# A change to a kernel

A Trainium2 kernel in raw Bass for eight cores. Each change is traced through the code before it is run; then its result is given, and at the end why.

## The inputs

From the reference program:

~~~python
kernel_name = 'mk_seq_postln_d1_jaxref_2048_860b9f'
def setup_inputs(seed: int = 0):
    np.random.seed(seed)
    _w = jnp.asarray
    def _L0_attn_setup():
        import jax, jax.numpy as jnp
        import numpy as np
        D_INNER = 2048
        D_STATE = 16
        DT_RANK = 128
        BATCH = 2
        SEQLEN = 2048
        key = jax.random.key(seed)
        ks = jax.random.split(key, 5)
        x = jax.random.normal(ks[0], (BATCH, SEQLEN, D_INNER), dtype=jnp.float32)
        x_proj_w = jax.random.normal(ks[1], (DT_RANK + 2 * D_STATE, D_INNER), dtype=jnp.float32) * (1.0 / np.sqrt(D_INNER))
        dt_proj_w = jax.random.normal(ks[2], (D_INNER, DT_RANK), dtype=jnp.float32) * (1.0 / np.sqrt(DT_RANK))
        dt_proj_b = jax.random.normal(ks[3], (D_INNER,), dtype=jnp.float32) * 0.1
        a_init = jnp.broadcast_to(jnp.arange(1, D_STATE + 1, dtype=jnp.float32)[None, :], (D_INNER, D_STATE))
        A_log = jnp.log(a_init)
        D_param = jnp.ones((D_INNER,), dtype=jnp.float32)
        return {'x': x, 'x_proj_w': x_proj_w, 'dt_proj_w': dt_proj_w, 'dt_proj_b': dt_proj_b, 'A_log': A_log, 'D_param': D_param}
    _L0_attn_in = _L0_attn_setup()
    def _L0_ffn_setup():
        import jax, jax.numpy as jnp
        import numpy as np
        EPS = 1e-07
        CURVATURE = 1.0
        MAX_NORM_RATIO = 0.99
        B, L, N, K = (4, 2048, 2048, 2048)
        def _ternary_init(key, n, k):
            rand = jax.random.normal(key, (n, k), dtype=jnp.float32)
            threshold = 0.5 * jnp.mean(jnp.abs(rand))
            return jnp.where(rand > threshold, 1.0, jnp.where(rand < -threshold, -1.0, 0.0)).astype(jnp.float32)
        key = jax.random.key(seed)
        kx, kw = jax.random.split(key)
        x = jax.random.normal(kx, (B, L, N), dtype=jnp.float32)
        weight = _ternary_init(kw, N, K)
        scale = jnp.full((K,), 1.0 / np.sqrt(N), dtype=jnp.float32)
        return {'x': x, 'weight': weight, 'scale': scale}
    _L0_ffn_in = _L0_ffn_setup()
    _d = {
        "L0_attn_x": _L0_attn_in["x"],
        "L0_attn_x_proj_w": _L0_attn_in["x_proj_w"],
        "L0_attn_dt_proj_w": _L0_attn_in["dt_proj_w"],
        "L0_attn_dt_proj_b": _L0_attn_in["dt_proj_b"],
        "L0_attn_A_log": _L0_attn_in["A_log"],
        "L0_attn_D_param": _L0_attn_in["D_param"],
        "L0_ffn_weight": _L0_ffn_in["weight"],
        "L0_ffn_scale": _L0_ffn_in["scale"],
    }
    _x0 = _d["L0_attn_x"]
    _d["L0_attn_x"] = jax.random.normal(jax.random.fold_in(jax.random.key(seed), 1), (8, 2048, 2048), dtype=_x0.dtype)
    del _x0
    return _d
~~~

## The kernel

This version passes the check below. Parts that the changes do not touch are left out, as marked.

~~~python
import numpy as np
import ml_dtypes
import concourse.bass as bass
import concourse.mybir as mybir
from concourse.bass_utils import run_bass_kernel_spmd
from contextlib import ExitStack
F32 = mybir.dt.float32
BF16 = mybir.dt.bfloat16
AF = mybir.ActivationFunctionType
ALU = mybir.AluOpType
L = 2048
DM = 2048
NST = 16
TL = 512
NCH = L // TL
NDT = DM // 128
NKT = 16
NTB = TL // 128
NP = NST // 2
STEPS = NDT * NP
NK = NCH * STEPS
NJ = NCH * NDT
# ... lines 23 to 25 left out
RD = 1.0 / DM
SEMS = (
    "const_in", "xpw_in", "dtw_in", "wc0", "wc1", "xq0", "xq1", "xq2",
    "xq3", "bct_in",
    "bc_scr", "ut0", "ut1", "ut2", "rt_in", "et0", "et1", "w0", "w1",
    "out_st", "memsets",
    "crep0", "crep2", "crep4", "crep6", "crep7", "ht0", "ht1", "ht2",
    "yt_mm", "bc_mm", "du_mm", "dpre_mm", "b_mm", "y_mm", "d_mm", "mean_mm",
# ... lines 34 to 46 stand in the diff
LAST = NCH - 1
S_MEAN = 10
S_MROW = 18
S_FFN = 13
S_RT = 13
S_SRR = (48, 52, 56, 60)
# ... lines 53 to 60 stand in the diff
S_BC = 90
S_DU = 106
S_XQ = (20, 30, 44, 74)
# ... lines 64 to 69 left out
P_STEP = 3
NR = 26
NG = 5
# ... lines 73 to 85 stand in the diff
    if tb is None:
        return base + ROWS.index(name) + 1
    return base + len(ROWS) + tb * len(PER_TB) + PER_TB.index(name) + 1
def n_last(name):
    return ROWS_LAST.index(name) + 1
# ... lines 91 to 94 left out
def r2_at(k, after):
    for c in range(LAST):
        for tb in range(NTB):
            if (c + 1) * STEPS + S_R2[tb] + after == k:
                return c, tb
    return None
# ... lines 101 to 104 left out
    return next(st for st in range(STEPS) if ffn_at(st) >= 17 * (kt + 1))
def partial_tiles():
    tiles = []
    for kt in range(NKT):
        st = P_FFN + sum(tiles) // P_STEP
        tiles.append(min((st - 16) // NP + 1, NDT - 2))
    return tiles
PART = partial_tiles()
def part_at(st):
# ... lines 114 to 123 stand in the diff
    return ("u_h", j + 1) if j < 2 else ("u", j - 1)
def gth(k):
    j, p = divmod(k, NP)
    return j * len(GP) + GP.index(p) + 1
class K:
    def build(s):
# ... lines 130 to 142 left out
        s.out_d = dr("out", [L, DM], F32, kind="ExternalOutput").ap()
        s.wbf_d = dr("wbf", [NKT, 128, NDT, 128], BF16, kind="Internal").ap()
        s.bcscr_d = dr("bcscr", [NP, 2 * TL], BF16, kind="Internal").ap()
        with ExitStack() as ctx:
            def sb(name, shape, dt):
                return ctx.enter_context(nc.sbuf_tensor(name, shape, dt))
# ... lines 149 to 156 left out
            s.eye_b = sb("eye_b", [128, 128], BF16)
            s.avg_b = sb("avg_b", [128, 128], BF16)
            s.sel_b = sb("sel_b", [128, 1], BF16)
            s.cw_scl = sb("cw_scl", [128, 1], F32)
            s.state = sb("state", [128, NDT, NST], BF16)
# ... lines 162 to 169 stand in the diff
            s.x_b = sb("x_b", [128, 24, TL], BF16)
            s.du_b = sb("du_b", [128, TL], BF16)
            s.bc32 = sb("bc32", [32, TL], BF16)
            s.bcT = sb("bcT", [128, NTB, 32], BF16)
            s.delta = sb("delta", [128, 3, TL], BF16)
            s.u_b = sb("u_b", [128, 2, TL], BF16)
            s.uT = sb("uT", [128, 3, NTB, 128], BF16)
            s.diagB = sb("diagB", [128, NP, NTB, 2, 128], BF16)
# ... lines 178 to 183 left out
            s.r_b = sb("r_b", [128, NR, TL], BF16)
            s.rT = sb("rT", [128, NTB, DM], BF16)
            s.w_sl = sb("w_sl", [128, 2, NDT, 128], BF16)
            s.e_k = sb("e_k", [128, 2, TL], BF16)
            s.eT = sb("eT", [128, NTB, DM], BF16)
            s.r2_b = sb("r2_b", [128, DM], F32)
            late_a = s.diagB[:].rearrange("p k b n t -> p (k b n t)"
                                          ).bitcast(F32)
# ... lines 192 to 198 stand in the diff
            s.ps_y = pb[:, 0:512]
# ... lines 200 to 206 stand in the diff
            s.sem = {nm: ctx.enter_context(nc.semaphore(nm)) for nm in SEMS}
            block = ctx.enter_context(nc.Block())
            block.sync(s.sync_program)
# ... lines 210 to 216 left out
    def part(s, kt):
        if kt == 15:
            return s.u_b[:].rearrange("p s t -> p (s t)").bitcast(F32)
        if kt in (9, 10):
            f = s.c_xpw[:].rearrange("p d r -> p (d r)").bitcast(F32)
            return f[:, (kt - 9) * TL:(kt - 8) * TL]
        if kt in (12, 13):
            f = s.c_dtw[:].bitcast(F32)
            return f[:, (kt - 12) * TL:(kt - 11) * TL]
        q = s.part_x(kt)
        return s.x_b[:, q:q + 2, :].rearrange("p s t -> p (s t)").bitcast(F32)
# ... lines 228 to 238 stand in the diff
        return s.C_rep[:, kt % NG, kt // NG % 2, :]
    def t(s, name):
        names = ("mean", "srr", "see", "r2sum", "r2sq", "lnq", "rq", "nmr",
                 "nm", "mm", "bq", "m2", "var", "ve", "epse", "lnve", "rs2",
                 "v2r", "v2", "lv", "v", "w", "num", "a", "d", "ld", "rd",
                 "f1", "o", "om", "lo", "ro", "f2", "ff", "srd", "w1",
                 "nm0", "sb", "ffe", "ffs", "mean2", "two", "arg", "c1")
        return s.tok[:, names.index(name), :]
    def sync_program(s, e):
        S = s.sem
# ... lines 249 to 257 left out
        for k in range(NK):
# ... lines 259 to 278 left out
            if c + 1 < NCH and st - (STEPS - 1) in GP:
                s.sync_crep(e, c + 1, st - (STEPS - 1))
            if 1 <= c < NCH and st + 1 in GP:
                s.sync_crep(e, c, st + 1)
            for g in range(NKT):
                if k == S_SUM - 4 + SUM_GAP * g:
# ... lines 285 to 316 stand in the diff
                e.wait_ge(S["e_ev"], n + 1)
                if kt == 0 and c > 0:
                    e.wait_ge(S["sq"], c * NTB)
                e.dma_start_transpose(
                    out=s.eT[:, :, kt * 128:(kt + 1) * 128],
                    in_=s.e_k[:, n % 2, :]
                ).then_inc(S["et1" if n % 2 else "et0"], 16)
    def sync_et_last(s, e, kt):
        S = s.sem
# ... lines 326 to 342 stand in the diff
        S = s.sem
        k = j * NP + TP[w]
# ... lines 345 to 352 left out
        S = s.sem
# ... lines 354 to 365 left out
    def sync_crep(s, e, c, p):
        S = s.sem
        if p == 0:
            e.wait_ge(S["bc_scr"], (c + 1) * 16)
        if c > 0:
            e.wait_ge(S["cmul"], gth(c * STEPS - NP + p))
# ... lines 372 to 375 left out
    def sync_ut(s, e, j):
        S = s.sem
        e.wait_ge(S[tile_u(j)[0]], tile_u(j)[1])
        if j >= 3:
            e.wait_ge(S["b_mm"], (j - 2) * NP)
# ... lines 381 to 387 stand in the diff
            e.wait_ge(S["r2"], c * NTB)
        e.dma_start_transpose(
            out=s.rT[:, :, i * 128:(i + 1) * 128],
            in_=s.r_b[:, (c * NDT + i) % NR, :]).then_inc(S["rt_in"], 16)
    def load_w(s, e, g):
        S = s.sem
# ... lines 394 to 398 left out
        if g >= NCH * NKT + 2:
            e.wait_ge(S["part_mm"], g - NCH * NKT - 1)
        elif g >= 2:
            e.wait_ge(S["ffn_mm"], g - 1)
        e.dma_start(out=s.w_sl[:, g % 2, 0:n, :],
                    in_=s.wbf_d[g % NKT, :, 0:n, :]
# ... lines 405 to 421 stand in the diff
        for q in range(4):
            s.gpsimd_x(e, 0, q)
# ... lines 424 to 428 left out
        for k in range(NK):
# ... lines 430 to 455 left out
            hit = r2_at(k, 5)
            if hit and hit[0] == LAST - 1:
                s.gpsimd_norm(e, hit[1])
# ... lines 459 to 466 stand in the diff
            e.wait_ge(S["d_mm"], (c * 4 + q - 6) * 4 + 4)
        j = c * NDT + q * 4
        xin = s.xT_d.rearrange("(dt p) l -> p dt l", p=128)[
            :, q * 4:q * 4 + 4, c * TL:(c + 1) * TL]
        e.dma_start(out=s.x_b[:, j % 24:j % 24 + 4, :], in_=xin
                    ).then_inc(S["xq%d" % q], 16)
    def tile_u(s, e, j, done):
        S = s.sem
# ... lines 475 to 480 left out
        e.tensor_tensor(s.u_b[:, j % 2, :], s.delta[:, j % 3, :],
                        s.x_slot(j), ALU.mult).then_inc(done, 1)
    def gpsimd_carry(s, e, j):
        S = s.sem
        e.wait_ge(S["a0"], j - NDT + 1)
        e.wait_ge(S["st_ev"], (j - NDT) * 2 + 2)
        if j - NDT >= 3:
            e.wait_ge(S["b_mm"], (j - 2) * NP)
# ... lines 489 to 493 left out
        S = s.sem
# ... lines 495 to 505 left out
    def diag_b(s, e, c, p, done):
        S = s.sem
        e.wait_ge(S["bct_in"], (c + 1) * 16)
        if c > 0:
            e.wait_ge(S["b_mm"], c * STEPS - NP + p + 1)
# ... lines 511 to 517 left out
        S = s.sem
# ... lines 519 to 527 left out
    def token_values(s, e, c, st):
        S = s.sem
        row = S["row"]
        t = s.t
        tt, ts = e.tensor_tensor, e.tensor_scalar
# ... lines 533 to 545 left out
        if st == S_V2:
            e.wait_ge(S["see"], (c + 1) * NTB)
            e.wait_ge(S["arow"], n_arow(c, "rs2"))
            tt(t("v2r"), t("see"), t("rs2"), ALU.mult).then_inc(row, 1)
# ... lines 550 to 552 left out
        if st == S_V2 + 2:
            e.wait_ge(S["arow"], n_arow(c, "w"))
            ts(t("num"), t("w"), -1.0, 1.0, ALU.mult, ALU.add
               ).then_inc(row, 1)
            ts(t("a"), t("v"), EPS_F, None, ALU.add).then_inc(row, 1)
            ts(t("w1"), t("w"), 1.0, None, ALU.add).then_inc(row, 1)
            after("w1")
            tt(t("d"), t("w1"), t("a"), ALU.mult).then_inc(row, 1)
        if st == S_V2 + 4:
            e.wait_ge(S["arow"], n_arow(c, "rd"))
            tt(t("f1"), t("num"), t("rd"), ALU.mult).then_inc(row, 1)
            after("f1")
            tt(t("o"), t("f1"), t("v"), ALU.mult).then_inc(row, 1)
            after("o")
            ts(t("om"), t("o"), EPS_F, None, ALU.max).then_inc(row, 1)
        if st == S_V2 + 6:
            e.wait_ge(S["arow"], n_arow(c, "ro"))
# ... lines 570 to 572 left out
            tt(t("ff"), t("f1"), t("f2"), ALU.mult).then_inc(row, 1)
    def token_mean(s, e, c, tb):
        row = s.sem["row"]
        t = s.t
        tt = e.tensor_tensor
        col = slice(tb, tb + 1)
# ... lines 579 to 581 left out
        e.wait_ge(row, n_row(c, "mm", tb))
        tt(t("bq")[:, col], t("epse")[:, col], t("mm")[:, col],
           ALU.subtract).then_inc(row, 1)
    def gpsimd_r2(s, e, c, tb):
        S = s.sem
        t = s.t
        row = S["row"]
# ... lines 589 to 595 stand in the diff
        e.tensor_scalar(t("nm0")[:, col], t("r2sum")[:, col], -RD, None,
                        ALU.mult).then_inc(row, 1)
        e.wait_ge(row, n_row(c, "nm0", tb))
        e.tensor_tensor(t("nm")[:, col], t("nm0")[:, col],
                        t("mean")[:, col], ALU.subtract).then_inc(row, 1)
        s.token_mean(e, c, tb)
    def gpsimd_norm(s, e, tb):
        S = s.sem
        t = s.t
        col = slice(tb, tb + 1)
        e.wait_ge(S["nmr"], n_a2(LAST - 1, tb))
# ... lines 607 to 627 stand in the diff
        for dt in range(NDT):
            if dt % 4 == 0:
# ... lines 630 to 633 left out
        e.wait_ge(S["du_ev"], 1)
        s.dpre_mm(e, 0, s.ps_f(1))
# ... lines 636 to 642 stand in the diff
            j, p = divmod(k, NP)
            if p == 0 and 2 <= j + 2 < NJ:
                s.tensor_dpre(e, j + 2)
            if 0 <= k + 1 < NK:
# ... lines 647 to 672 left out
    def tensor_dpre(s, e, j):
        S = s.sem
# ... lines 675 to 678 left out
        if dt == 3 and c > 0:
            e.wait_ge(S["mrow_ev"], c)
# ... lines 681 to 686 left out
        S = s.sem
# ... lines 688 to 701 left out
    def tensor_yt(s, e, k):
        S = s.sem
# ... lines 704 to 710 left out
        for tb in range(NTB):
            for n in range(2):
                mm = e.matmul(s.ps_y[:, tb * 128:(tb + 1) * 128],
# ... lines 714 to 717 left out
    def tensor_b(s, e, k):
        S = s.sem
# ... lines 720 to 730 left out
        for tb in range(NTB):
            for n in range(2):
                mm = e.matmul(
# ... lines 734 to 736 left out
            if tb == 0 and c > 0:
                if p == 0:
                    e.wait_ge(S["carry"], j - NDT + 1)
                e.matmul(s.ps_b[:, k % 2, 1, 0:1], s.eye_b[:],
                         s.carry[:, j % 3, p:p + 1], start=False, stop=True,
                         skip_group_check=True)
        mm.then_inc(S["b_mm"], 1)
    def tensor_misc(s, e, k, c, st):
        S = s.sem
# ... lines 746 to 770 left out
    def tensor_ffn(s, e, k, c, st):
        S = s.sem
        if c == 0 and st >= S_SUM and (st - S_SUM) % SUM_GAP == 0:
            g = (st - S_SUM) // SUM_GAP
            if g < NKT:
# ... lines 776 to 778 left out
                for dt in range(NDT):
                    mm = e.matmul(s.ps_f(g)[:, 0:128], s.avg_b[:],
# ... lines 781 to 806 left out
    def mrow_mm(s, e):
        for tb in range(NTB):
            e.matmul(s.ps_m[:, tb:tb + 1],
                     s.mean_b[:, tb * 128:(tb + 1) * 128],
                     s.sel_b[:, 0:1], start=True, stop=True,
                     skip_group_check=True).then_inc(s.sem["mrow_mm"], 1)
    def tensor_part(s, e, st):
        S = s.sem
        for m in range(part_at(st), part_at(st + 1)):
# ... lines 816 to 818 left out
            if i == 0:
                if kt < 2:
                    e.wait_ge(S["e_ev"], LAST * NKT - 1 + kt)
                else:
                    e.wait_ge(S["part_ev"], kt - 1)
                e.wait_ge(S["w1" if g % 2 else "w0"], (g // 2 + 1) * 16)
            if i == PART[kt] - 1:
                e.wait_ge(S["r_ev"], LAST * NDT + i + 1)
            mm = e.matmul(s.ps_f(kt), s.w_sl[:, g % 2, i, :],
                          s.r_b[:, (LAST * NDT + i) % NR, :],
                          start=(i == 0), stop=(i == PART[kt] - 1))
            if i == PART[kt] - 1:
                mm.then_inc(S["part_mm"], 1)
    def tensor_mean_last(s, e, dt):
        S = s.sem
        if dt == 0:
            e.wait_ge(S["sp_exp"], NJ)
        e.wait_ge(S["r_ev"], LAST * NDT + dt + 1)
# ... lines 837 to 839 left out
    def tensor_rest(s, e):
        S = s.sem
# ... lines 842 to 845 left out
        e.wait_ge(S["mean_ev"], NCH)
        s.ffn_mean(e, 0)
        s.ffn_mean(e, 1)
        s.mrow_mm(e)
        e.wait_ge(S["scan"], NK)
# ... lines 851 to 866 stand in the diff
            if kt < 2:
# ... lines 868 to 876 stand in the diff
        e.matmul(s.ps_late(kt), s.cw[:, kt, :], s.mean_b[:], start=False,
                 stop=True).then_inc(s.sem["ffn_mm"], 1)
    def scalar_program(s, e):
        S = s.sem
# ... lines 881 to 888 left out
        s.scalar_sp_exp(e, 0, s.ps_f(1))
        s.scalar_sp_ln(e, 0)
# ... lines 891 to 897 stand in the diff
            c, st = divmod(k, STEPS)
            j, p = divmod(k, NP)
            if k + 2 < NK:
                s.scalar_dae(e, k + 2)
            if p == 1 and j + 2 < NJ:
# ... lines 903 to 919 left out
            if c == 0 and st >= S_SUM + 2 and (st - S_SUM - 2) % SUM_GAP == 0:
                g = (st - S_SUM - 2) // SUM_GAP
                if g < NKT:
                    e.wait_ge(S["ffn_mm"], g + 1)
                    act(s.cw[:, g, :], s.ps_f(g)[:, 0:128], AF.Copy,
                        scale=s.cw_scl[:, 0:1]).then_inc(S["chi_ev"], 1)
# ... lines 926 to 932 left out
    def scalar_last(s, e):
        S = s.sem
        act = e.activation
        t = s.t
# ... lines 937 to 960 stand in the diff
        act(t("lv"), t("v2"), AF.Ln).then_inc(S["arow_l"], 1)
        after("lv")
        act(t("v"), t("lv"), AF.Exp, scale=0.5).then_inc(S["arow_l"], 1)
        after("v")
        act(t("w"), t("v"), AF.Exp, scale=-2.0).then_inc(S["arow_l"], 1)
        e.wait_ge(S["row_t"], n_last("arg"))
        act(t("lnq"), t("arg"), AF.Ln).then_inc(S["arow_l"], 1)
# ... lines 968 to 975 stand in the diff
        if c > 0:
            e.wait_ge(S["bct_in"], c * 16)
# ... lines 978 to 980 left out
        S = s.sem
# ... lines 982 to 989 left out
        S = s.sem
# ... lines 991 to 993 left out
    def scalar_dae(s, e, k):
        S = s.sem
# ... lines 996 to 1001 left out
        e.activation(s.dae_x[:, k % 3, 0, :], s.delta[:, j % 3, :], AF.Exp,
                     scale=s.c_A[:, n:n + 1])
# ... lines 1004 to 1007 left out
        S = s.sem
# ... lines 1009 to 1022 left out
        S = s.sem
# ... lines 1024 to 1029 left out
    def scalar_r(s, e, j):
        S = s.sem
        e.wait_ge(S["d_mm"], j + 1)
        if j >= NR:
            old = (j - NR) // NDT
            e.wait_ge(S["ffn_mm"], (old + 2) * NKT)
            e.wait_ge(S["rt_in"], (old + 1) * NDT * 16)
        e.activation(s.r_b[:, j % NR, :], s.ps_y, AF.Copy
                     ).then_inc(S["r_ev"], 1)
    def scalar_part(s, e, kt):
        S = s.sem
        e.wait_ge(S["part_mm"], kt + 1)
        if kt < 4:
            e.wait_ge(S["d_mm"], LAST * NDT)
        elif kt in (9, 10):
            e.wait_ge(S["du_mm"], NCH * NDT)
            e.wait_ge(S["bc_mm"], NCH * NDT)
        elif kt in (12, 13):
            e.wait_ge(S["dpre_mm"], NJ)
        elif kt == 15:
            e.wait_ge(S["ut%d" % ((NJ - 2) % 3)], ((NJ - 2) // 3 + 1) * 16)
            e.wait_ge(S["ut%d" % ((NJ - 1) % 3)], ((NJ - 1) // 3 + 1) * 16)
        else:
            e.wait_ge(S["d_mm"], LAST * NDT + s.part_x(kt) + 2)
        e.activation(s.part(kt), s.ps_f(kt), AF.Copy,
                     scale=s.c_scl[:, kt:kt + 1]).then_inc(S["part_ev"], 1)
    def scalar_mean(s, e, c):
        S = s.sem
        e.wait_ge(S["mean_mm"], (c + 1) * NDT)
        e.wait_ge(S["ffn_mm"], (c + 1) * NKT)
        e.activation(s.mean_b[:], s.ps_m, AF.Copy).then_inc(S["mhi_ev"], 1)
    def scalar_mrow(s, e, c):
        S = s.sem
        e.wait_ge(S["mrow_mm"], (c + 1) * NTB)
        if c > 0:
            e.wait_ge(S["row"], n_row(c - 1, "var"))
        e.activation(s.t("mean"), s.ps_m[:, 0:NTB], AF.Copy
                     ).then_inc(S["mrow_ev"], 1)
    def scalar_srr(s, e, c, tb):
        S = s.sem
        if tb == 0:
            e.wait_ge(S["rt_in"], (c + 1) * NDT * 16)
            if c > 0:
                e.wait_ge(S["out_st"], c * NTB * 16)
                e.wait_ge(S["row"], n_row(c - 1, "var"))
        else:
            e.wait_ge(S["srr"], c * NTB + tb)
        e.activation(s.r2_b[:], s.rT[:, tb, :], AF.Square,
                     accum_out=s.t("srr")[:, tb:tb + 1]).then_inc(S["srr"], 1)
    def scalar_tokens(s, e, c, st):
        S = s.sem
        act = e.activation
        t = s.t
        def after(name):
            e.wait_ge(S["arow"], n_arow(c, name))
        def after_row(name, tb=None):
# ... lines 1086 to 1090 left out
        for kt in range(NKT):
            if st == kt_done(kt):
                n = c * NKT + kt
                e.wait_ge(S["ffn_mm"], n + NKT + 1)
                if n >= 2:
                    e.wait_ge(S["et1" if n % 2 else "et0"], n // 2 * 16)
                act(s.e_k[:, n % 2, :], s.ps_f(n), AF.Copy,
                    scale=s.c_scl[:, kt:kt + 1]).then_inc(S["e_ev"], 1)
        for tb in range(NTB):
            col = slice(tb, tb + 1)
# ... lines 1101 to 1103 left out
            if st == S_SEE[tb]:
                if tb == 0:
                    e.wait_ge(S["et0"], (c + 1) * NKT // 2 * 16)
                    e.wait_ge(S["et1"], (c + 1) * NKT // 2 * 16)
                    e.wait_ge(S["srr"], (c + 1) * NTB)
                else:
                    e.wait_ge(S["see"], n)
                act(s.r2_b[:], s.eT[:, tb, :], AF.Square,
                    accum_out=t("see")[:, col]).then_inc(S["see"], 1)
        if st == S_VAR + 1:
            after_row("ve")
            act(t("lnve"), t("ve"), AF.Ln).then_inc(S["arow"], 1)
            after("lnve")
            act(t("rs2"), t("lnve"), AF.Exp, scale=-1.0
                ).then_inc(S["arow"], 1)
# ... lines 1119 to 1135 left out
    def scalar_r2(s, e, k):
        S = s.sem
        act = e.activation
        t = s.t
        def after_row(c, name, tb=None):
            e.wait_ge(S["row"], n_row(c, name, tb))
        hit = r2_at(k, 0)
        if hit:
            c, tb = hit
            after_row(c, "ff")
            act(s.eT[:, tb, :], s.eT[:, tb, :], AF.Copy,
                scale=t("ff")[:, tb:tb + 1],
                accum_out=t("r2sum")[:, tb:tb + 1]).then_inc(S["fe"], 1)
        if r2_at(k, 3):
            s.scalar_r2sq(e, *r2_at(k, 3))
        if r2_at(k, 4):
            c, tb = r2_at(k, 4)
            col = slice(tb, tb + 1)
            n = n_a2(c, tb)
            after_row(c, "bq", tb)
            e.wait_ge(S["sq"], n)
            act(t("lnq")[:, col], t("r2sq")[:, col], AF.Ln, scale=RD,
                bias=t("bq")[:, col]).then_inc(S["lnq"], 1)
            e.wait_ge(S["lnq"], n)
            act(t("rq")[:, col], t("lnq")[:, col], AF.Exp, scale=-0.5
                ).then_inc(S["rq"], 1)
            e.wait_ge(S["rq"], n)
            act(t("nmr")[:, col], t("nm")[:, col], AF.Copy,
                scale=t("rq")[:, col]).then_inc(S["nmr"], 1)
        hit = r2_at(k, 5)
        if hit and hit[0] < LAST - 1:
            c, tb = hit
            col = slice(tb, tb + 1)
            e.wait_ge(S["nmr"], n_a2(c, tb))
            act(s.r2_b[:], s.r2_b[:], AF.Identity,
                scale=t("rq")[:, col], bias=t("nmr")[:, col]
                ).then_inc(S["o_ev"], 1)
    def scalar_r2sq(s, e, c, tb):
        S = s.sem
        e.wait_ge(S["r2"], c * NTB + tb + 1)
        e.activation(s.eT[:, tb, :], s.r2_b[:], AF.Square,
                     accum_out=s.t("r2sq")[:, tb:tb + 1]
                     ).then_inc(S["sq"], 1)
    def vector_program(s, e):
# ... lines 1180 to 1188 stand in the diff
            e.memset(s.cw_scl[q:q + 1, :], -float(DM)
                     ).then_inc(S["memsets"], 1)
        e.wait_ge(S["a_exp"], 1)
# ... lines 1192 to 1218 left out
        S = s.sem
# ... lines 1220 to 1223 left out
    def vector_last(s, e):
        S = s.sem
        s.vector_mean(e, NCH)
        for kt in range(NKT):
            e.wait_ge(S["ffn_mm"], NCH * NKT + kt + 1)
            e.wait_ge(S["part_ev"], kt + 1)
            e.scalar_tensor_tensor(
                s.e_last(kt), s.ps_late(kt), s.c_scl[:, kt:kt + 1],
# ... lines 1232 to 1267 stand in the diff
        row = S["row_t"]
        e.wait_ge(S["mrow_ev"], NCH)
        e.tensor_tensor(t("m2"), t("mean"), t("mean"), ALU.mult
                        ).then_inc(row, 1)
        e.wait_ge(S["srr"], NCH * NTB)
        e.tensor_scalar(t("srd"), t("srr"), RD, None, ALU.mult
                        ).then_inc(row, 1)
        e.wait_ge(row, n_last("srd"))
        e.tensor_tensor(t("var"), t("srd"), t("m2"), ALU.subtract
                        ).then_inc(row, 1)
        e.wait_ge(row, n_last("var"))
        e.tensor_scalar(t("ve"), t("var"), EPS_LN, None, ALU.add
                        ).then_inc(row, 1)
        e.wait_ge(row, n_last("ve"))
        e.tensor_scalar(t("epse"), t("ve"), EPS_LN, None, ALU.mult
                        ).then_inc(row, 1)
        e.reciprocal(t("rs2"), t("ve")).then_inc(row, 1)
        e.wait_ge(row, n_last("epse"))
        e.tensor_tensor(t("sb"), t("srd"), t("epse"), ALU.add
                        ).then_inc(row, 1)
    def last_scale(s, e):
        S = s.sem
# ... lines 1290 to 1302 stand in the diff
        ts(t("num"), t("w"), -1.0, 1.0, ALU.mult, ALU.add).then_inc(row, 1)
        ts(t("a"), t("v"), EPS_F, None, ALU.add).then_inc(row, 1)
        e.wait_ge(row, n_last("a"))
        e.scalar_tensor_tensor(t("d"), t("w"), 1.0, t("a"), ALU.add,
                               ALU.mult).then_inc(row, 1)
        e.wait_ge(row, n_last("d"))
        e.reciprocal(t("rd"), t("d")).then_inc(row, 1)
        e.wait_ge(row, n_last("rd"))
        tt(t("f1"), t("num"), t("rd"), ALU.mult).then_inc(row, 1)
        e.wait_ge(row, n_last("f1"))
        tt(t("o"), t("f1"), t("v"), ALU.mult).then_inc(row, 1)
        e.wait_ge(row, n_last("o"))
        ts(t("om"), t("o"), EPS_F, None, ALU.max).then_inc(row, 1)
        e.wait_ge(row, n_last("om"))
        e.reciprocal(t("ro"), t("om")).then_inc(row, 1)
        e.wait_ge(row, n_last("ro"))
        ts(t("f2"), t("ro"), MAXN, 1.0, ALU.mult, ALU.min).then_inc(row, 1)
        e.wait_ge(row, n_last("f2"))
        tt(t("ff"), t("f1"), t("f2"), ALU.mult).then_inc(row, 1)
    def last_norm(s, e):
        S = s.sem
# ... lines 1324 to 1351 stand in the diff
        j, p = divmod(k, NP)
        if p % 4 == 0 and j > 0:
            e.wait_ge(S["st_ev"], min(j - 1, NJ - NDT - 1) * 2 + p // 4 + 1)
        if k >= NP and p in TP:
            e.wait_ge(S["ht%d" % TP.index(p)], j * 16)
# ... lines 1357 to 1359 left out
        e.wait_ge(S["b_mm"], k + 1)
# ... lines 1361 to 1364 left out
        e.tensor_tensor_scan(
# ... lines 1366 to 1368 left out
            init, ALU.mult, ALU.add).then_inc(S["scan"], 1)
# ... lines 1370 to 1405 left out
~~~

## The check

Each version is built for the chip and then run in the instruction-level simulator with its race detector on. The run must end, and the outputs must be finite and agree with the reference within bounds. A version can fail by a data race, a semaphore race, a deadlock, NaN or inf, wrong values, a read of memory that it has not written, or a refusal by the build. The simulator fills memory that was never written with NaN and refuses most reads of bytes that still belong to an earlier tile.

## Change 1, to the kernel above

~~~diff
--- before.py
+++ after.py
@@ -34,13 +34,13 @@
     "mrow_mm", "ffn_mm",
     "a_exp", "d1_add", "d0", "a0", "carry", "zero_col", "bc_ev", "du_ev", "sp_exp", "sp_ln", "dae", "st_ev",
     "r_ev", "mhi_ev", "mean_ev", "mrow_ev", "chi_ev", "cw_ev", "e_ev", "srr", "see",
-    "arow", "fe", "sq", "lnq", "rq", "se_mm", "sq_l", "arow_l", "t_a", "t_p",
-    "nmr", "o_ev", "o_ev_v", "cr_l",
+    "arow", "fe", "sq", "lnq", "rq", "sq_l", "arow_l",
+    "nmr", "o_ev", "o_ev_l",
     "a_neg", "diag_d", "diag_h", "diag", "diag_c", "scan", "row", "row_t", "r2",
     "cmul", "u_h", "u",
-    "part_mm", "part_ev", "wr0", "wr1", "wp0", "wp1", "wp2", "wp3",
-    "el0", "el1", "el2", "e_ev_v", "o_ev_p",
-)
+    "part_mm", "part_ev", "wr0", "wr1", "st_mm",
+    "et_l", "out_p", "x_l", "s_ev", "e_ev_v", "o_ev_p",
+) + tuple("wl%d" % kt for kt in range(2, 16))
 TP = (1, 3, 5)
 GP = (0, 2, 4, 6, 7)
 NTP = len(TP)
@@ -53,8 +53,9 @@
 S_VAR = 62
 S_SEE = (71, 74, 77, 80)
 S_V2 = 82
-RT_LAST = (120, 121, 121, 123, 123, 125, 125, 127, 127, 127, 127, 127, 128,
-           128, 129, 136)
+RT_LAST = (120, 121, 121, 123, 123, 125, 125)
+RT_SP = (7, 8, 9, 10)
+RT_ACT = (11, 12, 13)
 S_WR = 100
 S_R2 = (89, 98, 107, 116)
 FFN_STEP = 5
@@ -73,13 +74,11 @@
 ROWS = ("m2", "srd", "var", "ve", "epse", "v2r", "v2", "num", "a", "w1", "d",
         "f1", "o", "om", "f2", "ff")
 PER_TB = ("nm0", "nm", "mm", "bq")
-ROWS_LAST = ("m2", "srd", "var", "ve", "epse", "rs2", "sb", "sums", "v2r",
-             "v2", "num", "a", "d", "rd", "f1", "o", "om", "ro", "f2", "ff",
-             "ffe", "ffs", "mean2", "two", "mm", "q1", "q", "arg", "nmr",
-             "c1")
+ROWS_LAST = ("m2", "srd", "var", "ve", "epse", "rs2", "sb", "v2r", "v2",
+             "num", "a", "d", "rd", "f1", "o", "om", "ro", "f2", "ff", "ffe",
+             "ffs", "mean2", "two", "mm", "q1", "q", "arg", "nmr")
 AROWS_LAST = ("lv", "v", "w", "lnq", "rq")
-PIECES = ((0, 8), (8, 13), (13, 16))
-NPC = len(PIECES)
+ST_LAG = 2
 AROWS = ("lnve", "rs2", "lv", "v", "w", "ld", "rd", "lo", "ro")
 def n_row(c, name, tb=None):
     base = c * (len(ROWS) + NTB * len(PER_TB))
@@ -114,10 +113,8 @@
     return min(max(P_STEP * (st - P_FFN), 0), sum(PART))
 def part_done(kt):
     return P_FFN - (-sum(PART[:kt + 1]) // P_STEP)
-def rest_in(kt):
-    if kt < 2:
-        return "wr%d" % kt, 16
-    return "wp%d" % (kt % 4), (kt + 2) // 4 * 16
+def rest_at(kt):
+    return sum(NDT - PART[q] for q in range(4, kt))
 def mean_last(dt):
     return max(107 + dt, NP * dt + 17)
 def tile_u(j):
@@ -162,8 +159,7 @@
             s.cw = sb("cw", [128, NKT, 128], BF16)
             s.mean_b = sb("mean_b", [128, TL], BF16)
             s.tok = sb("tok", [128, 44, NTB], F32)
-            s.acc = sb("acc", [128, 2, NTB, NPC], F32)
-            s.sums = sb("sums", [128, 2, NTB], F32)
+            s.zero_b = sb("zero_b", [128, 3 * NTB], BF16)
             s.d0_f = sb("d0_f", [128, 1], F32)
             s.a0_f = sb("a0_f", [128, NP], F32)
             s.carry = sb("carry", [128, 3, NP], BF16)
@@ -192,7 +188,7 @@
             late_b = s.h[:].rearrange("p k n t -> p (k n t)").bitcast(F32)
             s.r2_late = (s.r2_b[:], late_a[:, 0:DM], late_a[:, DM:2 * DM],
                          late_b[:, 0:DM])
-            s.junk_late = late_b[:, DM:2 * DM]
+            s.prod = s.h[:, 4:8, :, :].rearrange("p k n t -> p (k n) t")
             pa = ctx.enter_context(nc.psum_tensor("pa", [128, 2048], F32))
             pb = ctx.enter_context(nc.psum_tensor("pb", [128, 2048], F32))
             s.ps_b = pa[:].rearrange("p (k n t) -> p k n t", k=2, n=2)
@@ -200,7 +196,7 @@
             s.ps_late = lambda kt: (
                 pb[:, 512 + kt % 6 * 512:1024 + kt % 6 * 512] if kt % 6 < 2
                 else pa[:, (kt % 6 - 2) * 512:(kt % 6 - 1) * 512])
-            s.ps_se = pb[:, 0:NTB]
+            s.ps_st = pb[:, 0:3 * NTB]
             s.ps_f = lambda g: pb[:, 512 + g % 2 * 512:1024 + g % 2 * 512]
             s.ps_m = pb[:, 1536:2048]
             s.ps_bc = pb[0:32, 1536:2048]
@@ -228,11 +224,26 @@
     def part_x(s, kt):
         return {0: 16, 1: 18, 2: 20, 3: 22, 4: 0, 5: 2, 6: 4, 7: 6, 8: 8,
                 11: 10, 14: 12}[kt]
-    def w_rest(s, kt):
-        if kt % 4 >= 2:
-            return s.w_sl[:, kt % 2, :, :]
-        q = 12 + 4 * (kt % 4)
-        return s.r_b[:, q:q + 4, :].rearrange("p s (d k) -> p (s d) k", k=128)
+    def w_rest(s, kt, dt):
+        if kt >= 4:
+            q = (rest_at(kt) + dt - PART[kt]) * 128
+            return s.diagB[:].rearrange("p k b n t -> p (k b n t)"
+                                        )[:, q:q + 128]
+        if kt >= 2:
+            return s.w_sl[:, kt % 2, dt, :]
+        q = 12 + 4 * kt + dt // 4
+        return s.r_b[:, q, dt % 4 * 128:dt % 4 * 128 + 128]
+    def w_rest_in(s, kt):
+        n = PART[kt]
+        if kt >= 4:
+            q = rest_at(kt) * 128
+            return s.diagB[:].rearrange("p k b n t -> p (k b n t)")[
+                :, q:q + (NDT - n) * 128].rearrange("p (d k) -> p d k", k=128)
+        if kt >= 2:
+            return s.w_sl[:, kt % 2, n:NDT, :]
+        q = 12 + 4 * kt
+        return s.r_b[:, q:q + 4, :].rearrange("p s (d k) -> p (s d) k", k=128
+                                              )[:, n:NDT, :]
     def e_last(s, kt):
         if kt < 2 * NG:
             return s.g[:, kt % NG, kt // NG, :]
@@ -285,32 +296,29 @@
                     s.load_w(e, g)
             if 0 < c < NCH:
                 s.sync_tokens(e, c - 1, st)
-            for i in range(NDT):
-                if k == LAST * STEPS + RT_LAST[i]:
-                    s.sync_rt(e, LAST, i)
+            for i, at in enumerate(RT_LAST):
+                if k == LAST * STEPS + at:
+                    s.transpose_r(e, LAST, i)
             if r2_at(k, 6) and c < LAST:
                 s.sync_out(e, *r2_at(k, 6))
-            if r2_at(k, 9) and c == LAST:
-                s.sync_out(e, *r2_at(k, 9))
-        for i in range(NDT):
-            if LAST * STEPS + RT_LAST[i] >= NK:
-                s.sync_rt(e, LAST, i)
+        for i in RT_SP + (NDT - 2, NDT - 1):
+            s.transpose_r(e, LAST, i)
         for kt in range(NKT):
             s.sync_et_last(e, kt)
         for i in range(2 * NTB):
             tb, half = divmod(i, 2)
             row = LAST * TL + tb * 128
             col = slice(half * DM // 2, (half + 1) * DM // 2)
-            e.wait_ge(S["o_ev_v"], i + 1)
+            e.wait_ge(S["o_ev_l"], i + 1)
             e.dma_start(out=s.out_d[row:row + 128, col],
-                        in_=s.r2_late[tb][:, col]
-                        ).then_inc(S["out_st"], 16)
-        e.wait_ge(S["out_st"], (LAST * NTB + 2 * NTB) * 16)
+                        in_=s.r2_late[tb][:, col]).then_inc(S["out_st"], 16)
+        e.wait_ge(S["out_p"], NTB * 16)
+        e.wait_ge(S["out_st"], (LAST - 1 + 2) * NTB * 16)
     def sync_tokens(s, e, c, st):
         S = s.sem
         i, off = divmod(st - S_RT, 2)
         if off == 0 and 0 <= i < NDT:
-            s.sync_rt(e, c, i)
+            s.transpose_r(e, c, i)
         for kt in range(NKT):
             if st == kt_done(kt):
                 n = c * NKT + kt
@@ -326,17 +334,13 @@
         e.wait_ge(S["e_ev_v"], kt + 1)
         if kt == 0:
             e.wait_ge(S["sq"], LAST * NTB)
-        pc = next(q for q in range(NPC) if kt < PIECES[q][1])
         e.dma_start_transpose(
             out=s.eT[:, :, kt * 128:(kt + 1) * 128], in_=s.e_last(kt)
-        ).then_inc(S["el%d" % pc], 16)
+        ).then_inc(S["et_l"], 16)
     def sync_out(s, e, c, tb):
         S = s.sem
         row = c * TL + tb * 128
-        if c == LAST - 1:
-            e.wait_ge(S["o_ev_p"], tb + 1)
-        else:
-            e.wait_ge(S["o_ev"], c * NTB + tb + 1)
+        e.wait_ge(S["o_ev"], c * NTB + tb + 1)
         e.dma_start(out=s.out_d[row:row + 128, :], in_=s.r2_b[:]
                     ).then_inc(S["out_st"], 16)
     def sync_ht(s, e, j, w):
@@ -381,7 +385,7 @@
         e.dma_start_transpose(out=s.uT[:, j % 3, :, :],
                               in_=s.u_b[:, j % 2, :]
                               ).then_inc(S["ut%d" % (j % 3)], 16)
-    def sync_rt(s, e, c, i):
+    def transpose_r(s, e, c, i):
         S = s.sem
         e.wait_ge(S["r_ev"], c * NDT + i + 1)
         if i == 0 and c > 0:
@@ -405,17 +409,15 @@
                     ).then_inc(S["w1" if g % 2 else "w0"], 16)
     def load_w_rest(s, e, kt):
         S = s.sem
-        n = PART[kt]
         if kt < 2:
             e.wait_ge(S["ffn_mm"], NCH * NKT)
             e.wait_ge(S["rt_in"], LAST * NDT * 16)
         elif kt < 4:
             e.wait_ge(S["part_mm"], NKT - 3 + kt)
         else:
-            e.wait_ge(S["ffn_mm"], NCH * NKT + kt - 3)
-        e.dma_start(out=s.w_rest(kt)[:, n:NDT, :],
-                    in_=s.wbf_d[kt, :, n:NDT, :]
-                    ).then_inc(S[rest_in(kt)[0]], 16)
+            e.wait_ge(S["b_mm"], NK)
+        e.dma_start(out=s.w_rest_in(kt), in_=s.wbf_d[kt, :, PART[kt]:NDT, :]
+                    ).then_inc(S["wr%d" % kt if kt < 2 else "wl%d" % kt], 16)
     def gpsimd_program(s, e):
         S = s.sem
         e.dma_start(out=s.c_xpw[:], in_=s.xpw_d).then_inc(S["xpw_in"], 16)
@@ -459,8 +461,16 @@
         s.gpsimd_cmul(e, NK - 1)
         for kt in range(2, NKT):
             s.load_w_rest(e, kt)
-        for tb in (1, 3):
-            s.norm_r(e, tb, S["t_p"])
+        for kt in range(NKT):
+            s.gpsimd_prod(e, kt)
+    def gpsimd_prod(s, e, kt):
+        S = s.sem
+        e.wait_ge(S["e_ev_v"], kt + 1)
+        if kt >= 4:
+            e.wait_ge(S["st_mm"], kt - 3)
+        e.tensor_tensor(s.prod[:, 4 + kt % 4, :], s.e_last(kt),
+                        s.r_b[:, (LAST * NDT + kt) % NR, :], ALU.mult
+                        ).then_inc(S["x_l"], 1)
     def gpsimd_x(s, e, c, q):
         S = s.sem
         if c * 4 + q >= 6:
@@ -589,7 +599,9 @@
         col = slice(tb, tb + 1)
         n = c * NTB + tb
         e.wait_ge(S["fe"], n + 1)
-        if n > 0:
+        if c == LAST - 1 and tb > 0:
+            e.wait_ge(S["out_p"], tb * 16)
+        elif n > 0:
             e.wait_ge(S["out_st"], n * 16)
         e.tensor_tensor(s.r2_b[:], s.eT[:, tb, :], s.rT[:, tb, :], ALU.add
                         ).then_inc(S["r2"], 1)
@@ -607,21 +619,10 @@
         e.tensor_scalar(s.r2_b[:], s.r2_b[:], t("rq")[:, col],
                         t("nmr")[:, col], ALU.mult, ALU.add
                         ).then_inc(S["o_ev_p"], 1)
-    def norm_r(s, e, tb, done):
-        S = s.sem
-        col = slice(tb, tb + 1)
-        scale, bias = s.t("rq")[:, col], s.t("nmr")[:, col]
-        e.wait_ge(S["rt_in"], NJ * 16)
-        e.wait_ge(S["row_t"], n_last("nmr"))
-        for half in range(2):
-            cols = slice(half * DM // 2, (half + 1) * DM // 2)
-            out, r = s.r2_late[tb][:, cols], s.rT[:, tb, cols]
-            if tb % 2 == 0:
-                e.activation(out, r, AF.Identity, scale=scale, bias=bias
-                             ).then_inc(done, 1)
-            else:
-                e.tensor_scalar(out, r, scale, bias, ALU.mult, ALU.add
-                                ).then_inc(done, 1)
+        row = (LAST - 1) * TL + tb * 128
+        e.wait_ge(S["o_ev_p"], tb + 1)
+        e.dma_start(out=s.out_d[row:row + 128, :], in_=s.r2_b[:]
+                    ).then_inc(S["out_p"], 16)
     def tensor_program(s, e):
         S = s.sem
         e.wait_ge(S["xpw_in"], 16)
@@ -636,7 +637,7 @@
         e.wait_ge(S["bc_ev"], 1)
         s.dpre_mm(e, 1, s.ps_m)
         e.wait_ge(S["const_in"], 80)
-        e.wait_ge(S["memsets"], 8)
+        e.wait_ge(S["memsets"], 9)
         e.wait_ge(S["diag_d"], NDT)
         for k in range(-1, NK + LAG):
             c, st = divmod(k, STEPS)
@@ -851,16 +852,27 @@
         for kt in range(2, NKT):
             s.ffn_rest(e, kt, PART[kt], NDT)
             s.ffn_mean(e, kt)
-        e.wait_ge(S["mrow_ev"], NCH)
-        for tb in range(NTB):
-            for kt in range(NKT):
-                if tb == 0:
-                    e.wait_ge(S["e_ev_v"], kt + 1)
-                mm = e.matmul(s.ps_se[:, tb:tb + 1],
-                              s.e_last(kt)[:, tb * 128:(tb + 1) * 128],
-                              s.avg_b[:, 0:1], start=(kt == 0),
+            if kt == 2:
+                e.wait_ge(S["mrow_ev"], NCH)
+                e.matmul(s.ps_st, s.eye_b[:], s.zero_b[:], start=True,
+                         stop=False, skip_group_check=True)
+            if kt >= ST_LAG:
+                s.sums_mm(e, kt - ST_LAG)
+        for kt in range(NKT - ST_LAG, NKT):
+            s.sums_mm(e, kt)
+    def sums_mm(s, e, kt):
+        S = s.sem
+        e.wait_ge(S["e_ev_v"], kt + 1)
+        for q, ap in enumerate((s.e_last(kt), s.prod[:, kt % 4, :],
+                                s.prod[:, 4 + kt % 4, :])):
+            if q > 0:
+                e.wait_ge(S["sq_l" if q == 1 else "x_l"], kt + 1)
+            for tb in range(NTB):
+                mm = e.matmul(s.ps_st[:, q * NTB + tb:q * NTB + tb + 1],
+                              ap[:, tb * 128:(tb + 1) * 128],
+                              s.avg_b[:, 0:1], start=False,
                               stop=(kt == NKT - 1), skip_group_check=True)
-        mm.then_inc(S["se_mm"], 1)
+        mm.then_inc(S["st_mm"], 1)
     def ffn_rest(s, e, kt, first, end):
         S = s.sem
         if first == PART[kt]:
@@ -868,9 +880,9 @@
                 e.wait_ge(S["part_ev"], NKT - 1 + kt)
             elif kt >= 6:
                 e.wait_ge(S["e_ev_v"], kt - 5)
-            e.wait_ge(S[rest_in(kt)[0]], rest_in(kt)[1])
+            e.wait_ge(S["wr%d" % kt if kt < 2 else "wl%d" % kt], 16)
         for dt in range(first, end):
-            e.matmul(s.ps_late(kt), s.w_rest(kt)[:, dt, :],
+            e.matmul(s.ps_late(kt), s.w_rest(kt, dt),
                      s.r_b[:, (LAST * NDT + dt) % NR, :],
                      start=(dt == PART[kt]), stop=False)
     def ffn_mean(s, e, kt):
@@ -891,7 +903,7 @@
         s.scalar_sp_exp(e, 1, s.ps_m)
         s.scalar_sp_ln(e, 1)
         e.wait_ge(S["a_neg"], 1)
-        e.wait_ge(S["memsets"], 8)
+        e.wait_ge(S["memsets"], 9)
         s.scalar_dae(e, 0)
         s.scalar_dae(e, 1)
         for k in range(NK):
@@ -937,24 +949,19 @@
         for kt in range(NKT):
             if LAST * STEPS + part_done(kt) >= NK:
                 s.scalar_part(e, kt)
+        for i in RT_ACT:
+            s.transpose_r(e, LAST, i)
         s.scalar_r(e, NJ - 1)
         s.scalar_mean(e, LAST)
         s.scalar_mrow(e, LAST)
-        for tb in range(NTB):
-            s.scalar_srr(e, LAST, tb)
-        for pc, (first, end) in enumerate(PIECES):
-            e.wait_ge(S["el%d" % pc], (end - first) * 16)
-            for tb in range(NTB):
-                n = pc * NTB + tb
-                if pc == 0 and tb == 0:
-                    e.wait_ge(S["srr"], NCH * NTB)
-                if n >= 2:
-                    e.wait_ge(S["sq_l"], n - 1)
-                act(s.r2_b[:, tb % 2 * 1024:tb % 2 * 1024
-                           + (end - first) * 128],
-                    s.eT[:, tb, first * 128:end * 128], AF.Square,
-                    accum_out=s.acc[:, 0, tb, pc:pc + 1]
-                    ).then_inc(S["sq_l"], 1)
+        for kt in range(NKT):
+            if kt < 2 * NTB and kt % 2 == 0:
+                s.scalar_srr(e, LAST, kt // 2)
+            e.wait_ge(S["e_ev_v"], kt + 1)
+            if kt >= 4:
+                e.wait_ge(S["st_mm"], kt - 3)
+            act(s.prod[:, kt % 4, :], s.e_last(kt), AF.Square
+                ).then_inc(S["sq_l"], 1)
         def after(name):
             e.wait_ge(S["arow_l"], AROWS_LAST.index(name) + 1)
         e.wait_ge(S["row_t"], n_last("v2"))
@@ -968,8 +975,13 @@
         after("lnq")
         act(t("rq"), t("lnq"), AF.Exp, scale=-0.5).then_inc(S["arow_l"], 1)
         after("rq")
-        s.norm_r(e, 0, S["t_a"])
-        s.norm_r(e, 2, S["t_a"])
+        e.wait_ge(S["row_t"], n_last("nmr"))
+        for i in range(2 * NTB):
+            tb, half = divmod(i, 2)
+            out = s.r2_late[tb][:, half * DM // 2:(half + 1) * DM // 2]
+            e.wait_ge(S["s_ev"], i + 1)
+            act(out, out, AF.Identity, scale=t("rq")[:, tb:tb + 1],
+                bias=t("nmr")[:, tb:tb + 1]).then_inc(S["o_ev_l"], 1)
     def scalar_bc(s, e, c):
         S = s.sem
         e.wait_ge(S["bc_mm"], (c + 1) * NDT)
@@ -1180,9 +1192,10 @@
         S = s.sem
         e.memset(s.dae_x[:, :, 1, 0:1], 0.0).then_inc(S["zero_col"], 1)
         e.memset(s.avg_b[:], RD).then_inc(S["memsets"], 1)
+        e.memset(s.zero_b[:], 0.0).then_inc(S["memsets"], 1)
         e.memset(s.sel_b[:], 0.0).then_inc(S["memsets"], 1)
         e.memset(s.cw_scl[:], 0.0).then_inc(S["memsets"], 1)
-        e.wait_ge(S["memsets"], 3)
+        e.wait_ge(S["memsets"], 4)
         for q in (0, 32):
             e.memset(s.sel_b[q:q + 1, :], 1.0).then_inc(S["memsets"], 1)
         for q in (0, 32, 64):
@@ -1232,36 +1245,8 @@
                 s.part(kt), ALU.mult, ALU.add).then_inc(S["e_ev_v"], 1)
             if kt == 9:
                 s.last_variance(e)
-            if kt >= 11 and kt < 15:
-                s.cross(e, 0, kt - 11)
-        for pc in (1, 2):
-            for tb in range(NTB):
-                s.cross(e, pc, tb)
         s.last_scale(e)
         s.last_norm(e)
-        for i in range(2 * NTB):
-            tb, half = divmod(i, 2)
-            cols = slice(half * DM // 2, (half + 1) * DM // 2)
-            e.wait_ge(S["t_p" if tb % 2 else "t_a"], tb // 2 * 2 + half + 1)
-            e.wait_ge(S["row_t"], n_last("c1"))
-            e.scalar_tensor_tensor(
-                s.r2_late[tb][:, cols], s.eT[:, tb, cols],
-                s.t("c1")[:, tb:tb + 1], s.r2_late[tb][:, cols],
-                ALU.mult, ALU.add).then_inc(S["o_ev_v"], 1)
-    def cross(s, e, pc, tb):
-        S = s.sem
-        first, end = PIECES[pc]
-        n = pc * NTB + tb
-        if tb == 0:
-            e.wait_ge(S["el%d" % pc], (end - first) * 16)
-            e.wait_ge(S["rt_in"], NJ * 16)
-        if n >= 2:
-            e.wait_ge(S["cr_l"], n - 1)
-        e.scalar_tensor_tensor(
-            s.junk_late[:, tb % 2 * 1024:tb % 2 * 1024 + (end - first) * 128],
-            s.eT[:, tb, first * 128:end * 128], 1.0,
-            s.rT[:, tb, first * 128:end * 128], ALU.mult, ALU.mult,
-            accum_out=s.acc[:, 1, tb, pc:pc + 1]).then_inc(S["cr_l"], 1)
     def last_variance(s, e):
         S = s.sem
         t = s.t
@@ -1290,13 +1275,10 @@
         t = s.t
         row = S["row_t"]
         ts, tt = e.tensor_scalar, e.tensor_tensor
-        e.wait_ge(S["sq_l"], NPC * NTB)
-        e.wait_ge(S["cr_l"], NPC * NTB)
-        e.tensor_reduce(s.sums[:].rearrange("p s b -> p (s b)"),
-                        s.acc[:].rearrange("p s b q -> p (s b) q"),
-                        mybir.AxisListType.X, ALU.add).then_inc(row, 1)
-        e.wait_ge(row, n_last("sums"))
-        tt(t("v2r"), s.sums[:, 0, :], t("rs2"), ALU.mult).then_inc(row, 1)
+        see = s.ps_st[:, NTB:2 * NTB]
+        e.wait_ge(S["st_mm"], NKT)
+        e.scalar_tensor_tensor(t("v2r"), see, float(DM), t("rs2"), ALU.mult,
+                               ALU.mult).then_inc(row, 1)
         e.wait_ge(row, n_last("v2r"))
         ts(t("v2"), t("v2r"), EPS_F * EPS_F, None, ALU.max).then_inc(row, 1)
         e.wait_ge(S["arow_l"], AROWS_LAST.index("w") + 1)
@@ -1324,28 +1306,36 @@
         t = s.t
         row = S["row_t"]
         tt, stt = e.tensor_tensor, e.scalar_tensor_tensor
-        e.wait_ge(S["se_mm"], 1)
+        mean_e, see, ser = (s.ps_st[:, q * NTB:(q + 1) * NTB]
+                            for q in range(3))
         e.wait_ge(row, n_last("ff"))
-        tt(t("ffe"), s.ps_se, t("ff"), ALU.mult).then_inc(row, 1)
-        tt(t("ffs"), s.sums[:, 0, :], t("ff"), ALU.mult).then_inc(row, 1)
+        tt(t("ffe"), mean_e, t("ff"), ALU.mult).then_inc(row, 1)
+        tt(t("ffs"), see, t("ff"), ALU.mult).then_inc(row, 1)
         e.wait_ge(row, n_last("ffe"))
         tt(t("mean2"), t("ffe"), t("mean"), ALU.add).then_inc(row, 1)
         e.wait_ge(row, n_last("ffs"))
-        stt(t("two"), s.sums[:, 1, :], 2.0, t("ffs"), ALU.mult, ALU.add
+        stt(t("two"), ser, 2.0, t("ffs"), ALU.mult, ALU.add
             ).then_inc(row, 1)
         e.wait_ge(row, n_last("mean2"))
         tt(t("mm"), t("mean2"), t("mean2"), ALU.mult).then_inc(row, 1)
         e.wait_ge(row, n_last("two"))
         tt(t("v2r"), t("two"), t("ff"), ALU.mult).then_inc(row, 1)
         e.wait_ge(row, n_last("q1"))
-        stt(t("v2"), t("v2r"), RD, t("sb"), ALU.mult, ALU.add
-            ).then_inc(row, 1)
+        tt(t("v2"), t("v2r"), t("sb"), ALU.add).then_inc(row, 1)
         e.wait_ge(row, n_last("q"))
         tt(t("arg"), t("v2"), t("mm"), ALU.subtract).then_inc(row, 1)
-        e.wait_ge(S["arow_l"], AROWS_LAST.index("rq") + 1)
-        stt(t("nmr"), t("mean2"), -1.0, t("rq"), ALU.mult, ALU.mult
-            ).then_inc(row, 1)
-        tt(t("c1"), t("ff"), t("rq"), ALU.mult).then_inc(row, 1)
+        e.wait_ge(S["et_l"], NKT * 16)
+        e.wait_ge(S["rt_in"], NJ * 16)
+        for i in range(2 * NTB):
+            tb, half = divmod(i, 2)
+            cols = slice(half * DM // 2, (half + 1) * DM // 2)
+            stt(s.r2_late[tb][:, cols], s.eT[:, tb, cols],
+                t("ff")[:, tb:tb + 1], s.rT[:, tb, cols], ALU.mult, ALU.add
+                ).then_inc(S["s_ev"], 1)
+            if i == 0:
+                e.wait_ge(S["arow_l"], AROWS_LAST.index("rq") + 1)
+                stt(t("nmr"), t("mean2"), -1.0, t("rq"), ALU.mult, ALU.mult
+                    ).then_inc(row, 1)
     def vector_scan(s, e, k):
         S = s.sem
         c = k // STEPS
~~~

### Trace

1. Diff, in order.
- SEMS: drops se_mm, t_a, t_p, o_ev_v, cr_l, el*, wp*; adds o_ev_l, st_mm, et_l, out_p, x_l, s_ev, wl2..wl15.
- RT_LAST shrinks to 7 entries; RT_SP and RT_ACT are added.
- ROWS_LAST, ST_LAG and rest_at change; acc and sums go; zero_b [128,12] comes.
- junk_late becomes prod on h[:, 4:8]; ps_se becomes ps_st = pb[:, 0:12].
- w_rest for kt>=4 moves into diagB.
- Sync: rT transposes are split with ACT; chunk LAST-1 stores leave sync; the final wait changes.
- GpSimd: gpsimd_prod is added; gpsimd_norm stores on out_p; gpsimd_r2 waits on out_p.
- Tensor: zeroing matmul and sums_mm. Scalar: transposes, srr interleaved with squares, final affine. Vector: cross is removed, last_norm rewritten.

2. Are the row_t numbers consistent? last_variance makes 7 increments, sb being 7. last_scale makes v2r 8, v2 9, num 10 up to ff 19. last_norm makes ffe 20, ffs 21, mean2 22, two 23, mm 24, q1 25, q 26, arg 27, nmr 28. The list has 28 names in that order, so this agrees.

3. Do the sums have the right scale? `s.avg_b[:, 0:1]` holds RD, so see is sum(e²)/DM. `see, float(DM), t("rs2")` restores the sum, and the removed RD factor in v2 is now inside two. The affine forms rq*(ff*e + r) - mean2*rq. Values hold.

4. Is ps_st accumulated soundly? The zero matmul with start=True writes all 12 columns, clears that bank's bits and sets those 12. Later start=False matmuls add, per the Trainium skill's PSUM page. ps_y shares the bank; its last ACT read precedes scalar_mrow, and the PE waits for `mrow_ev` NCH. VectorE reads only after `st_mm` reaches 16, which is after the last PE write. No collision there.

5. Does prod overlap live data? h has 8 slots p; prod is p=4..7, and r2_late[3] is p=0..3. Reuse of prod[kt % 4] waits for `st_mm` kt-3: kt=4 waits for 1, which is sums_mm(0). At kt=15 the wait is 12, sums_mm(11), the same slot 3. Ordered.

6. Does diagB hold the rest weights? It has 8192 bf16 columns, 64 blocks. P_FFN is left out, so rest_at(16) cannot be formed exactly; with P_FFN = 72 the PART sequence gives 58 blocks. The exact space cannot be closed. Overwriting is gated by `b_mm` NK, and r2_late[1] and [2] are written only after `st_mm` 16.

7. Do ACT transposes overwrite rT early? Only i == 0 waits for r2. ACT itself waited for r2 = 12 in scalar_r2sq at local step 116+3 = 119, before scalar_last. The rt_in total is 7 + 4 + 2 + 3 = 16 transposes. Two transposing queues can be in flight together; the Trainium skill's DMA page warns that this silently corrupts both destinations on silicon. Whether the simulator shows that is not stated.

8. Which waits counted the stores that moved? Question: does any reader of `out_st` still expect chunk LAST-1 there? The loop now stores only under
`if r2_at(k, 6) and c < LAST:`
r2_at returns tile chunk c' at k = (c'+1)*128 + S_R2[tb] + 6. With S_R2 = 89..116 the local step is 95..122, so the loop's c is c'+1. For c' = 0 and 1, c is 1 and 2 and the stores are issued: 8 stores, out_st = 128. For c' = 2, c = 3 = LAST, so nothing is issued; the removed `r2_at(k, 9)` branch did that. Those four stores now go from gpsimd_norm with `.then_inc(S["out_p"], 16)`.
The final wait agrees: `(LAST - 1 + 2) * NTB * 16` = 256 = 128 from the loop plus 8 final half-row stores of 16.

9. Readers of out_st: gpsimd_r2 for c'=2, tb=0 has n=8 and waits for 128, which is met; tb>0 moved to out_p. The remaining printed reader is scalar_srr, which the diff does not alter:
`if c > 0: e.wait_ge(S["out_st"], c * NTB * 16)`
For c=LAST=3, tb=0 this is 3*4*16 = 192. Before the final stores the counter stops at 128.

10. Could the final stores lift it to 192? Four of them would be needed. Each waits for `o_ev_l` i+1. That semaphore is incremented only by the loop at the end of scalar_last, after the kt loop. scalar_srr(LAST, 0) is called in that kt loop at kt=0, ahead on the same in-order ACT queue. So ACT waits for out_st 192, sync for o_ev_l 1, and o_ev_l for ACT. The cycle is closed.

11. Consequences: ACT never issues the first square, so sq_l stays 0. The PE stops in sums_mm(0) at `sq_l` 1. VectorE at kt=9 cannot pass `srr` 16. GpSimd stops once prod reuse needs st_mm. Nothing else printed increments out_st.

12. Weighing: the stale 192 is met on every schedule, before any final value is written. The dual-queue transposes are only possible trouble, and the diagB total is not closed by visible lines. The run is expected to stop with ACT waiting in scalar_srr for the last chunk: a deadlock.

Verdict before the run: it deadlocks (chance of passing: 3 in 100).

### Result

The version failed with a data race.

~~~text
RaceCondition: Serialization hazard (transpose DMA then transpose DMA): the earlier instruction completes at semaphore $127 >= 1024 and engine Activation has only waited for $127 >= 1008 when the current instruction issues; two descriptor streams (different issuing engines or SWDGE queues) may have crossbar transposes in flight at the same time. On trn2 both complete with status ok while whole source rows can land in the wrong columns of both destinations. Make that engine wait for the value the earlier instruction completes at, its full completion count: a smaller count, or waiting only until the earlier instruction has issued, is not enough.
Earlier instruction:
I-1287 :  SP DmaTransposeAnt out=[dt.bfloat16@hT_set+1024:[[3072, 128], [128, 8], [1, 128]]] in=[dt.bfloat16@h_set+3072:[[8192, 128], [1, 1024]]] tile_src_rows=16 tile_src_cols=128  update:S[ht1]+=16
Current instruction:
I-16581 : ACT DmaTransposeAnt out=[dt.bfloat16@rT_set+1408:[[8192, 128], [2048, 4], [1, 128]]] in=[dt.bfloat16@r_b_set+3584:[[13312, 128], [1, 512]]] tile_src_rows=16 tile_src_cols=128  update:S[rt_in]+=16
~~~

## Trying a fix

Step 7 found it: the SP transpose on `ht1` completes at 1024, and ACT has waited for only 1008 when it issues the `rT` transpose of `i` = 11. One stream must issue all. Steps 9 and 10 hold too: `scalar_srr` needs `out_p`, not 192 of `out_st`.

~~~diff
--- before.py
+++ after.py
@@ -55,6 +55,5 @@
 S_V2 = 82
 RT_LAST = (120, 121, 121, 123, 123, 125, 125)
-RT_SP = (7, 8, 9, 10)
-RT_ACT = (11, 12, 13)
+RT_SP = (7, 8, 9, 10, 11, 12, 13)
 S_WR = 100
 S_R2 = (89, 98, 107, 116)
@@ -950,6 +949,4 @@
             if LAST * STEPS + part_done(kt) >= NK:
                 s.scalar_part(e, kt)
-        for i in RT_ACT:
-            s.transpose_r(e, LAST, i)
         s.scalar_r(e, NJ - 1)
         s.scalar_mean(e, LAST)
@@ -1083,5 +1080,8 @@
             e.wait_ge(S["rt_in"], (c + 1) * NDT * 16)
             if c > 0:
-                e.wait_ge(S["out_st"], c * NTB * 16)
+                if c == LAST:
+                    e.wait_ge(S["out_p"], NTB * 16)
+                else:
+                    e.wait_ge(S["out_st"], c * NTB * 16)
                 e.wait_ge(S["row"], n_row(c - 1, "var"))
         else:
~~~

SP now issues all 7 + 7 + 2 = 16 last `rT` transposes, so no second stream remains, and `rt_in` still reaches 1024. `out_p` reaches 64 from four GpSimd stores before `scalar_srr` rewrites `r2_b`, which opens the cycle of step 10. The tail after it has not run: the reuse of `h` as `prod` and the new sums could hide another fault, though their printed waits order them. Chance of passing: 80 in 100.

The patched version passed the check.

The run confirms that with every r transpose on SP and the `out_p` wait in `scalar_srr` the check passes; it was not run on a chip. The patch cures the fault, and gives up only the split of the r transposes between SP and ACT. No run tested the `out_p` hunk alone. "One stream must issue all" is stricter than the rule: the ACT loop could also be kept, with waits for SP's full counts and the converse waits on SP, which was not run. Two statements of the try rest partly on left-out lines: that no second stream remains, which the printed transposes show only for themselves, and that the waits order the first writes of `prod` after the old readers of `h`.

## Why change 1 failed

The deciding rule stands in the message and in the Trainium skill's DMA page: SP and ACT are separate descriptor streams, so the later one's first transpose must wait for the earlier one's full count. Before the change these lines were protected because the printed transposes all went out from SP.

A chip can be harmed: the page measured whole source rows in wrong columns with status ok. Whether this pair overlaps there is not run.

The second fault was read from the code and not shown by a run. Its rule is that when stores move to another semaphore, every wait that counted them has to be recounted, and what still needs them has to be ordered after them again, as here by a wait on the new semaphore.

The trace in hindsight. Step 7 reached the place and let it go: "Whether the simulator shows that is not stated." Step 12 then called it "only possible trouble". A missing wait is missing on every schedule: for i = 11 `transpose_r` has only the `r_ev` wait, a compute count. The ACT loop also stands ahead of `scalar_srr` in `scalar_last`, so the hazard is met before the forecast deadlock.

Steps 8 and 9 and the closed cycle of step 10 hold by the printed code. Steps 10 and 11 misplace where the other engines would stop. With the PE held in `sums_mm(0)`, which is called at kt = 2, `ffn_mm` reaches only NCH * NKT + 3, so VectorE would stop at kt = 3 on `ffn_mm`, not at kt = 9 on `srr`. GpSimd in `gpsimd_prod` and SP in `sync_et_last` would then stop at kt = 3 on `e_ev_v` 4, before they reach `st_mm` or `o_ev_l`. The race stopped the run before this deadlock could show, and the patched version mends both.

To carry over. When a change issues some DMA transposes, or gathers with transpose, from a second stream, check both ways that a transpose is issued only after the full completion count of every transpose the other stream may still have in flight. A wait on the source data's compute semaphore does not by itself order the two streams.
